# ScalarE prologue: squared-sum statistic of the first weight block, with a DRAM round trip that broadcasts it across partitions

A Trainium2 kernel in raw Bass, reviewed for correctness before it was run.

## The reference

~~~python
import numpy as np
import jax
import jax.numpy as jnp
def _softmax(x, axis=-1):
    return jax.nn.softmax(x, axis=axis)
def _gelu(x):
    return jax.nn.gelu(x, approximate=True)
def _silu(x):
    return jax.nn.silu(x)
def _sigmoid(x):
    return jax.nn.sigmoid(x)
def _layernorm(x, axis=-1, eps=1e-05):
    m = jnp.mean(x, axis=axis, keepdims=True)
    v = jnp.var(x, axis=axis, keepdims=True)
    return (x - m) / jnp.sqrt(v + eps)
def _scatter_add(tgt, idx, src, axis=0):
    return tgt.at[idx].add(src)
def _segment_sum(src, seg, n):
    return jax.ops.segment_sum(src, seg, n)
kernel_name = 'mk_metaformer_d1_conv_nchw128_r2_fd9990'
def setup_inputs(seed: int=0):
    np.random.seed(seed)
    _w = jnp.asarray
    def _rec_inputs():
        import jax
        import jax.numpy as jnp
        _gk = jax.random.key(seed)
        x = -0.0001142 + 0.9999 * jax.random.normal(jax.random.fold_in(_gk, 1), (16, 64, 36, 100), jnp.float32)
        return x
    x = _rec_inputs()
    def _L0_conv_setup():
        import jax, jax.numpy as jnp
        import numpy as np
        B, C, H, W = (16, 64, 36, 100)
        K, PAD = (9, 4)
        def conv1d(x, w):
            return jax.lax.conv_general_dilated(x, w, window_strides=(1,), padding=[(PAD, PAD)], dimension_numbers=('NCH', 'OIH', 'NCH'))
        def sweep_fwd(seq, w):
            def step(carry, row):
                new = row + jax.nn.relu(conv1d(carry, w))
                return (new, new)
            _, out = jax.lax.scan(step, seq[0], seq[1:])
            return jnp.concatenate([seq[:1], out], axis=0)
        def sweep_bwd(seq, w):
            rev = seq[::-1]
            def step(carry, row):
                new = row + jax.nn.relu(conv1d(carry, w))
                return (new, new)
            _, out = jax.lax.scan(step, rev[0], rev[1:-1])
            return jnp.concatenate([seq[:1], out[::-1], seq[-1:]], axis=0)
        key = jax.random.key(seed)
        kx, kd, ku, kr, kl = jax.random.split(key, 5)
        s = 0.03
        return {'x': jax.random.normal(kx, (B, C, H, W), jnp.float32), 'w_d': jax.random.normal(kd, (C, C, 1, K), jnp.float32) * s, 'w_u': jax.random.normal(ku, (C, C, 1, K), jnp.float32) * s, 'w_r': jax.random.normal(kr, (C, C, K, 1), jnp.float32) * s, 'w_l': jax.random.normal(kl, (C, C, K, 1), jnp.float32) * s}
    _L0_conv_all = _L0_conv_setup()
    _L0_conv_in = {k: v for k, v in _L0_conv_all.items() if k in ('w_d', 'w_u', 'w_r', 'w_l')}
    del _L0_conv_all
    def _L0_ffn_setup():
        import jax, jax.numpy as jnp
        import numpy as np
        B, N, D, C, E, K = (8, 4096, 64, 64, 8, 2)
        key = jax.random.key(seed)
        k0, k1, k2 = jax.random.split(key, 3)
        x = jax.random.normal(k0, (B, N, D), dtype=jnp.float32)
        router_w = jax.random.normal(k1, (D, E), dtype=jnp.float32) * 0.05
        router_b = jnp.zeros((E,), dtype=jnp.float32)
        expert_w = jax.random.normal(k2, (E, D, C), dtype=jnp.float32) * (1.0 / np.sqrt(D))
        expert_b = jnp.zeros((E, C), dtype=jnp.float32)
        return {'x': x, 'router_w': router_w, 'router_b': router_b, 'expert_w': expert_w, 'expert_b': expert_b}
    _L0_ffn_all = _L0_ffn_setup()
    _L0_ffn_in = {k: v for k, v in _L0_ffn_all.items() if k in ('router_w', 'router_b', 'expert_w', 'expert_b')}
    del _L0_ffn_all
    return {'x': x, 'L0_conv_w_d': _L0_conv_in['w_d'], 'L0_conv_w_u': _L0_conv_in['w_u'], 'L0_conv_w_r': _L0_conv_in['w_r'], 'L0_conv_w_l': _L0_conv_in['w_l'], 'L0_ffn_router_w': _L0_ffn_in['router_w'], 'L0_ffn_router_b': _L0_ffn_in['router_b'], 'L0_ffn_expert_w': _L0_ffn_in['expert_w'], 'L0_ffn_expert_b': _L0_ffn_in['expert_b']}
def reference(x, L0_conv_w_d, L0_conv_w_u, L0_conv_w_r, L0_conv_w_l, L0_ffn_router_w, L0_ffn_router_b, L0_ffn_expert_w, L0_ffn_expert_b):
    import jax
    import jax.numpy as jnp
    def _L0_conv_ref(x, w_d, w_u, w_r, w_l):
        import jax, jax.numpy as jnp
        import numpy as np
        B, C, H, W = (16, 64, 36, 100)
        K, PAD = (9, 4)
        def conv1d(x, w):
            return jax.lax.conv_general_dilated(x, w, window_strides=(1,), padding=[(PAD, PAD)], dimension_numbers=('NCH', 'OIH', 'NCH'))
        def sweep_fwd(seq, w):
            def step(carry, row):
                new = row + jax.nn.relu(conv1d(carry, w))
                return (new, new)
            _, out = jax.lax.scan(step, seq[0], seq[1:])
            return jnp.concatenate([seq[:1], out], axis=0)
        def sweep_bwd(seq, w):
            rev = seq[::-1]
            def step(carry, row):
                new = row + jax.nn.relu(conv1d(carry, w))
                return (new, new)
            _, out = jax.lax.scan(step, rev[0], rev[1:-1])
            return jnp.concatenate([seq[:1], out[::-1], seq[-1:]], axis=0)
        wd = w_d[:, :, 0, :]
        wu = w_u[:, :, 0, :]
        wr = w_r[:, :, :, 0]
        wl = w_l[:, :, :, 0]
        rows = jnp.transpose(x, (2, 0, 1, 3))
        rows = sweep_fwd(rows, wd)
        rows = sweep_bwd(rows, wu)
        x = jnp.transpose(rows, (1, 2, 0, 3))
        cols = jnp.transpose(x, (3, 0, 1, 2))
        cols = sweep_fwd(cols, wr)
        cols = sweep_bwd(cols, wl)
        return jnp.transpose(cols, (1, 2, 3, 0))
    def _L0_ffn_ref(x, router_w, router_b, expert_w, expert_b):
        import jax, jax.numpy as jnp
        import numpy as np
        B, N, D, C, E, K = (8, 4096, 64, 64, 8, 2)
        router_probs = jax.nn.softmax(x @ router_w + router_b, axis=-1)
        top_p, top_i = jax.lax.top_k(router_probs, K)
        top_p = top_p / jnp.sum(top_p, axis=-1, keepdims=True)
        expert_out = jnp.einsum('bnd,edc->bnec', x, expert_w) + expert_b
        gathered = jnp.take_along_axis(expert_out, top_i[..., None], axis=2)
        return jnp.einsum('bnk,bnkc->bnc', top_p, gathered)
    def _gn(v, G=32, eps=1e-05):
        B_, C_, H_, W_ = v.shape
        g = v.reshape(B_, G, C_ // G, H_, W_)
        m = jnp.mean(g, axis=(2, 3, 4), keepdims=True)
        s = jnp.var(g, axis=(2, 3, 4), keepdims=True)
        return ((g - m) / jnp.sqrt(s + eps)).reshape(v.shape)
    def _ln_c(v, eps=1e-06):
        m = jnp.mean(v, axis=1, keepdims=True)
        s = jnp.var(v, axis=1, keepdims=True)
        return (v - m) / jnp.sqrt(s + eps)
    def _ln_t(v, eps=1e-05):
        m = jnp.mean(v, axis=-1, keepdims=True)
        s = jnp.var(v, axis=-1, keepdims=True)
        return (v - m) / jnp.sqrt(s + eps)
    def _to_tokens(v):
        B_, C_, H_, W_ = v.shape
        return v.reshape(B_, C_, H_ * W_).transpose(0, 2, 1)
    def _from_tokens(t, like):
        B_, C_, H_, W_ = like.shape
        return t.transpose(0, 2, 1).reshape(B_, C_, H_, W_)
    x = x + _L0_conv_ref(_ln_c(x), L0_conv_w_d, L0_conv_w_u, L0_conv_w_r, L0_conv_w_l)
    t = _to_tokens(x)
    t = t + _L0_ffn_ref(_ln_t(t), L0_ffn_router_w, L0_ffn_router_b, L0_ffn_expert_w, L0_ffn_expert_b)
    x = _from_tokens(t, x)
    return x
_drawn_inputs = setup_inputs
def setup_inputs(seed=0):
    import zlib
    import numpy as np
    out = dict(_drawn_inputs(seed))
    spreads = {'L0_ffn_router_b': (0.0, 0.1), 'L0_ffn_expert_b': (0.0, 0.368)}
    factors = {}
    for name, (base, spread) in spreads.items():
        noise = np.random.default_rng([zlib.crc32(name.encode()), seed]).standard_normal(out[name].shape)
        drawn = base * np.exp(spread * noise) if base else spread * noise
        out[name] = jnp.asarray(drawn.astype(out[name].dtype))
    for name, factor in factors.items():
        out[name] = (out[name] * factor).astype(out[name].dtype)
    return out
~~~

## The kernel before

This version passed the check below.

Parts that the change does not touch are left out, as marked.

~~~python
from contextlib import ExitStack
import concourse.bass as bass
from concourse import mybir
F32 = mybir.dt.float32
F32R = mybir.dt.float32r
ALU = mybir.AluOpType
ACT = mybir.ActivationFunctionType
AX = mybir.AxisListType
def metaformer_kernel(nc, x, x_col, w_d, w_u, w_r, w_l, router_w, router_b, expert_w, expert_b, out):
    HP, P, G, W, BG = out.shape
    B, C, H = G * BG, P // 2, 2 * HP
    E = expert_w.shape[0]
    WP = W // 2
    SH = w_d.shape[1]
    SHIFTS = [0, -1, 1, -2, 2]
    REG = B * W
    NV, NH = BG * WP, HP * BG
    CH = 4
    NC = REG // CH
    TN = 128
    TILES = -(-REG // TN)
    TAIL = REG - (TILES - 1) * TN
    NG = TILES * 2
    TC = 3
    NCK = -(-TILES // TC)
    TOKS = TILES * TN
    CLW = P + 2 * E
    BIG = 1.0e30
    ctx = ExitStack()
    with ctx:
        def sb(name, shape, dt=F32):
            return ctx.enter_context(nc.sbuf_tensor(name, shape, dt))
        def sem(name):
            return ctx.enter_context(nc.semaphore(name))
        act_buf = sb("act_buf", [P, HP * REG])
        rows = act_buf[:, :].rearrange("p (h g n) -> p h g n", h=H, g=G)
        cols = act_buf[:, :].rearrange("p (j g w b) -> p j g w b", j=HP, g=G, w=W)
        x_in = sb("x_in", [P, 2, CH, NC])
        COLS = 5
        NBLK = W // COLS
        x_blk = x_in[:, :, :, :].rearrange("p s c n -> p s (c n)")[:, :, 0:COLS * REG * HP // W].rearrange(
            "p s (i g j b) -> p s i g j b", i=COLS, g=G, j=HP)
        parts = sb("parts", [P, 2 * 2 * TOKS], F32R)
        nwv = SH * P
        vw = parts[:, 0:4 * nwv].rearrange("p (k l s m) -> p k l s m", k=2, l=2, s=SH)
        carry = parts[:, 4 * nwv:4 * nwv + 2 * G * NV].rearrange("p (l g n) -> p l g n", l=2, g=G)
        tok = parts[:, :].rearrange("p (s l n) -> p s l n", s=2, l=2)
        NSM = NG * E
        scratch = sb("scratch", [P, 2 * E * P + 6 * NSM])
        raw_w = scratch[:, 0:2 * nwv].rearrange("p (k s m) -> p k s m", k=2, s=SH)
        new_row = scratch[:, 0:2 * 2 * G * NV].rearrange("p (a q g n) -> p a q g n", a=2, q=2, g=G)
        sm = scratch[:, 2 * E * P:].rearrange("p (k n e) -> p k n e", k=6, e=E)
        logit, hit, first = (sm[:, k] for k in range(3))
        gate = [sm[:, 3], sm[:, 4]]
        raw_logit = sm[:, 5]
        xt = x_in[:, :, :, :].rearrange("p s c n -> p (s c n)")
        tl = xt[:, 0:NCK * TC * CLW].rearrange("p (b t n) -> p b t n", b=NCK, t=TC)
        sqt = xt[:, NCK * TC * CLW:TC * (NCK * CLW + 2 * P)].rearrange("p (b t n) -> p b t n", b=2, t=TC)
        stat = sb("stat", [P, 3, 2, 2 * TC])
        late = sb("late", [P, SH * 2 * P])
        hw = late[:, 0:2 * nwv].rearrange("p (k s m) -> p k s m", k=2, s=SH)
        more = sb("more", [P, E * P])
        x_parts = sb("x_parts", [P, 2, 2, NC], F32R)
        sq_parts = parts[:, 2 * 2 * TOKS - 2 * 2 * NC:].rearrange("p (b l n) -> p b l n", b=2, l=2)
        early = act_buf[:, (HP - 8) * REG:(HP - 8) * REG + 3 * 4 * NC].rearrange("p (k b n) -> p k b n", k=3, b=4)
        kbuf = sb("kbuf", [P, G, HP, BG])
        spare = sb("spare", [P, 3 * 2 * NC])
        sq, lnv, rstd = (spare[:, 2 * NC * k:2 * NC * (k + 1)].rearrange("p (b n) -> p b n", b=2) for k in range(3))
        gated = [scratch[:, 0:E * P], scratch[:, E * P:2 * E * P], late[:, 0:E * P], more[:, :],
                 spare[:, 0:E * P], spare[:, E * P:2 * E * P]]
        gated = [g.rearrange("p (e m) -> p e m", e=E) for g in gated]
        ident = sb("ident", [P, P])
        mean_w = sb("mean_w", [P, P])
        cl_w = sb("cl_w", [P, CLW])
        center_w = cl_w[:, 0:P]
        mean_r = sb("mean_r", [P, P], F32R)
        center_r = sb("center_r", [P, P], F32R)
        eps_c = sb("eps_c", [P, 3])
        rank_w = sb("rank_w", [P, NG, E])
        ew = sb("ew", [P, E * C + E])
        eb = sb("eb", [P, E * C + E])
        em = sb("em", [P, 2, E * C], F32R)
        best = sb("best", [P, 3, NG])
        twin = [ctx.enter_context(nc.psum_tensor(f"twin{i}", [P, 2, 512], F32)) for i in range(4)]
        banks = [twin[i // 2][:, i % 2] for i in range(8)]
        CONV = [0, 1]
        CEN, VAR = [2, 3], [4, 5]
        CEN0, VAR0 = [2, 3, 6, 7], [4, 5]
        FRONT = CH + 2
        SUMS, LOG, CTB = [4, 5], 6, 7
        PREP = [6, 7]
        FILL_CT, FILL_TB = [7, 0, 1, 2, 3], [4, 5, 7, 4, 5]
        ACT_TILES = (9, 11, 12)
        COPY_TILES = (0, 6, 7, 8, 10)
        TERMS = [(0, 0), (0, 1), (1, 0)]
        LAG = 3
        SEQ = 2 * TILES
        QUAD = 4
        GROUPS = -(-TILES // QUAD)
        def act_gates(j, p):
            tiles = ACT_TILES + COPY_TILES
            return len(tiles) * j + sum(a <= p for a in tiles)
        bias_row = banks[LOG][:, 2 * NSM + 3 * NG:2 * NSM + 3 * NG + E]
        def stage_of(k):
            k = k % SEQ
            return k if k < 6 else (k - 6) % 5
        def stage(slot, p):
            return gated[stage_of(TILES * slot + p)]
        def stage_age(slot, p):
            k = TILES * slot + p
            return next(d for d in range(1, SEQ + 1) if stage_of(k - d) == stage_of(k))
        def tiles_of(c):
            return range(TC * c, min(TC * (c + 1), TILES))
        def later(n):
            return not isinstance(n, int) or n > 0
        NCST = 4 + E + 3 + 1
        SMN = 17
        GAP_STEP = 8
        EX_STEP = 12
        TURN_AT = [(0, 0), (1, 1), (2, 1), (3, 1), (4, 1)]
        COPY_AT = [(0, 0), (1, 0), (2, 1), (3, 1), (4, 1)]
        VAR_AT = [(0, 0), (2, 0), (3, 0), (3, 2), (4, 2)]
        INV_AT = [(2, 1), (3, 1), (4, 0), (5, 1), (6, 0)]
        SCALE_AT = [(2, 0), (3, 0), (4, 0), (4, 0), (4, 0)]
        BACK_AT = [(5, 1), (7, 0), (7, 1), (9, 0), (11, 0)]
        HIGH_AT = [(6, 0), (6, 1), (8, 0), (8, 1), (10, 1)]
        LOW_AT = [(5, 2), (7, 0), (7, 2), (9, 0), (11, 0)]
        STEP_AT = [(6, 2), (7, 1), (7, 1), (8, 0), (8, 0), (8, 1), (9, 0), (10, 0), (10, 2), (11, 0), (11, 0), (11, 1), (11, 1), (12, 0), (12, 1), (12, 1), (12, 2)]
        EXP_AT = (10, 1)
        def at(table, p, place):
            return [c for c, when in enumerate(table) if when == (p, place)]
        s_wd = sem("s_wd")
        s_wu = sem("s_wu")
        s_wcol = sem("s_wcol")
        s_eraw = sem("s_eraw")
        s_x = [[sem(f"s_x{slot}{g}") for g in range(G)] for slot in range(2)]
        s_id0 = sem("s_id0")
        s_id = sem("s_id")
        s_cst = sem("s_cst")
        s_wh = sem("s_wh")
        s_wv = sem("s_wv")
        s_cmean = sem("s_cmean")
        s_em = sem("s_em")
        s_cr = sem("s_cr")
        s_row0 = sem("s_row0")
        s_xp = sem("s_xp")
        s_sqa = sem("s_sqa")
        s_sqb = sem("s_sqb")
        s_d = sem("s_d")
        s_sq = sem("s_sq")
        s_v = sem("s_v")
        s_ln = sem("s_ln")
        s_r = sem("s_r")
        s_xn = sem("s_xn")
        s_h = [sem(f"s_h{g}") for g in range(G)]
        s_l = [sem(f"s_l{g}") for g in range(G)]
        s_mm = [sem(f"s_mm{g}") for g in range(G)]
        s_new = [sem(f"s_new{g}") for g in range(G)]
        s_trv = sem("s_trv")
        s_tra = sem("s_tra")
        s_k = [sem(f"s_k{g}") for g in range(G)]
        s_hm = [sem(f"s_hm{g}") for g in range(G)]
        s_xc = [sem("s_xc0"), sem("s_xc1")]
        s_cb = [sem(f"s_cb{g}") for g in range(G)]
        s_ct = sem("s_ct")
        s_sq2 = sem("s_sq2")
        s_cp = sem("s_cp")
        s_vr = sem("s_vr")
        s_ln2 = sem("s_ln2")
        s_r2 = sem("s_r2")
        s_xn2 = sem("s_xn2")
        s_tb = sem("s_tb")
        s_th = sem("s_th")
        s_tl = sem("s_tl")
        s_sm = sem("s_sm")
        s_ex = sem("s_ex")
        s_p = sem("s_p")
        s_g = sem("s_g")
        s_ga = sem("s_ga")
        s_ps = sem("s_ps")
        s_y = sem("s_y")
        s_o = sem("s_o")
        s_out = sem("s_out")
        block = ctx.enter_context(nc.Block())
        def halves(slot):
            return x_in[:, slot].rearrange("p (g a) n -> p g (a n)", g=G)
        @block.sync
        def _(sp):
            def load(j, slot):
                for g in range(G):
                    sp.dma_start(halves(slot)[:, g], x[j, :, g]).then_inc(s_x[slot][g], 16)
            load(0, 0)
            load(1, 1)
            sp.dma_start(raw_w[:, 1], w_u).then_inc(s_wu, 16)
            sp.dma_start(hw[:, 0], w_r).then_inc(s_wcol, 16)
            sp.dma_start(hw[:, 1], w_l).then_inc(s_wcol, 16)
            for q in range(2):
                half = slice(q * C, (q + 1) * C)
                sp.dma_start(ew[half, 0:E * C].rearrange("p (e c) -> p e c", e=E),
                              expert_w.rearrange("e d c -> d e c")).then_inc(s_eraw, 16)
                sp.dma_start(ew[half, E * C:], router_w).then_inc(s_eraw, 16)
            sp.dma_start(eb[:, 0:E * C],
                          expert_b.rearrange("(o e) c -> o (e c)", o=1).broadcast_to([P, E * C])).then_inc(s_eraw, 16)
            sp.dma_start(eb[:, E * C:], router_b.rearrange("(o e) -> o e", o=1).broadcast_to([P, E])).then_inc(s_eraw, 16)
            with sp.Fori(1, HP // 2) as i:
                for slot in range(2):
                    sp.wait_ge(s_d, 2 * CH * i - CH + CH * slot)
                    load(2 * i + slot, slot)
            def load_columns(k, slot):
                sp.dma_start(x_in[:, slot].rearrange("p c n -> p (c n)")[:, 0:COLS * REG * HP // W], x_col[k]).then_inc(s_xc[slot], 16)
            for slot in range(2):
                sp.wait_ge(s_d, CH * (HP - 1 + slot))
                load_columns(slot, slot)
            with sp.Fori(1, NBLK // 2) as i:
                for slot in range(2):
                    for g in range(G):
                        sp.wait_ge(s_cb[g], W + 2 * COLS * (i - 1) + COLS * (slot + 1) - 1)
                    load_columns(2 * i + slot, slot)
            def store(j):
                sp.wait_ge(s_o, 2 + GROUPS * (j + 1))
                for g in range(G):
                    sp.dma_start(out[j, :, g], cols[:, j, g]).then_inc(s_out, 16)
            with sp.Fori(0, HP) as j:
                store(j)
            sp.wait_ge(s_out, HP * 32)
        @block.gpsimd
        def _(pool):
            nc.gpsimd.memset(ident[:, :], 0.0).then_inc(s_id0, 1)
            pool.wait_ge(s_id0, 1)
            nc.gpsimd.affine_select(out=ident[:, :], in_=ident[:, :], compare_op=ALU.not_equal, fill=1.0,
                                    base=0, pattern=[[-1, P]], channel_multiplier=1).then_inc(s_id, 1)
            zero = eps_c[:, 2:3]
            def split_x(slot, c, n, b):
                m = n - FRONT
                src = x_in[:, slot, c]
                pool.wait_ge(s_d, n - 1)
                nc.gpsimd.tensor_tensor(x_parts[:, b, 0], src, zero.to_broadcast([P, NC]), ALU.add).then_inc(s_xp, 1)
                pool.wait_ge(s_xp, 2 * m + 1)
                nc.gpsimd.tensor_tensor(x_parts[:, b, 1], src, x_parts[:, b, 0].bitcast(F32), ALU.subtract).then_inc(s_xp, 1)
            pool.wait_ge(s_cst, NCST)
            for c in range(FRONT - CH, CH):
                pool.wait_ge(s_x[1][c // 2], 16)
                split_x(1, c, CH + c, c % 2)
            with pool.Fori(1, HP // 2) as i:
                for slot in range(2):
                    for c in range(CH):
                        pool.wait_ge(s_x[slot][c // 2], 16 * (i + 1))
                        split_x(slot, c, CH * (2 * i + slot) + c, c % 2)
            def copy_back(u, i, slot, w):
                for g in range(G):
                    pool.wait_ge(s_k[g], u + 1)
                    nc.gpsimd.tensor_tensor(cols[:, :, g, w], kbuf[:, g], x_blk[:, slot, i, g], ALU.add).then_inc(s_cb[g], 1)
            def columns(k, slot, visit, count=COLS):
                pool.wait_ge(s_xc[slot], 16 * visit)
                for i in range(count):
                    copy_back(k * COLS + (W - 1 + i), i, slot, k * -COLS + (W - 1 - i))
            for slot in range(2):
                columns(slot, slot, 1)
            with pool.Fori(1, NBLK // 2 - 1) as k:
                for slot in range(2):
                    columns(2 * k + slot, slot, k + 1)
            columns(NBLK - 2, 0, NBLK // 2)
            columns(NBLK - 1, 1, NBLK // 2, COLS - 1)
            for g in range(G):
                t = cols[:, :, g, 0]
                nc.gpsimd.tensor_tensor(t, t, x_blk[:, 1, COLS - 1, g], ALU.add).then_inc(s_cb[g], 1)
            def pair_sums(j, slot, p):
                pool.wait_ge(s_g, TILES * j + p + 1)
                if p in ACT_TILES + COPY_TILES:
                    pool.wait_ge(s_ga, act_gates(j, p))
                buf = stage(slot, p)
                if p in COPY_TILES:
                    odd = buf[:, :, C:P]
                    scl = gate[slot][:, 2 * p + 1].unsqueeze(2).to_broadcast([P, E, C])
                    nc.gpsimd.tensor_tensor(odd, odd, scl, ALU.mult).then_inc(s_ps, 1)
                    return
                nc.gpsimd.tensor_tensor(buf[:, 0:4], buf[:, 0:4], buf[:, 4:8], ALU.add).then_inc(s_ps, 1)
            def scale_tokens(j, slot, c):
                n, b, k = NCK * j + c, (slot + c) % 2, len(tiles_of(c))
                inv = stat[:, 2, b, 0:2 * k].rearrange("p (t q) -> p t q", q=2).unsqueeze(3)
                lg = raw_logit[:, 2 * TC * c:2 * TC * c + 2 * k].rearrange("p (t q) e -> p t q e", q=2)
                xl = tl[:, c, 0:k, P:].rearrange("p t (q e) -> p t q e", q=2)
                xn = tl[:, c, 0:k, 0:P].rearrange("p t (q c) -> p t q c", q=2)
                pool.wait_ge(s_cp, n + 1)
                pool.wait_ge(s_r2, n + 1)
                if c == 0 and later(j):
                    pool.wait_ge(s_sm, SMN * (j - 1) + 1)
                nc.gpsimd.tensor_tensor(lg, xl, inv.to_broadcast([P, k, 2, E]), ALU.mult)
                nc.gpsimd.tensor_tensor(xn, xn, inv.to_broadcast([P, k, 2, C]), ALU.mult).then_inc(s_xn2, 1)
            def region(j, slot, now):
                for p in range(TILES):
                    for place in range(2):
                        if place == 1:
                            pair_sums(j, slot, p)
                        if now is not None:
                            for c in at(SCALE_AT, p, place):
                                scale_tokens(now, 1 - slot, c)
            for c in range(NCK):
                scale_tokens(0, 0, c)
            region(0, 0, 1)
            with pool.Fori(1, HP // 2 - 1) as i:
                region(2 * i - 1, 1, 2 * i)
                region(2 * i, 0, 2 * i + 1)
            region(HP - 3, 1, HP - 2)
            region(HP - 2, 0, HP - 1)
            region(HP - 1, 1, None)
        @block.scalar
        def _(act):
            act.dma_start(raw_w[:, 0], w_d).then_inc(s_wd, 16)
            nc.scalar.preload_act_table_set("natural_log_exp_and_others")
            def square(n, b):
                act.wait_ge(s_d, n + 1)
                for dst in (sq_parts[:, b, 0], sq[:, b]):
                    act.activation(dst, banks[CEN[b]][:, 0:NC], ACT.Square).then_inc(s_sqa, 1)
            def inv_std(n, b):
                act.wait_ge(s_v, n + 1)
                act.wait_ge(s_xn, n + 1)
                act.activation(lnv[:, b], banks[VAR[b]][:, 0:NC], ACT.Ln, bias=eps_c[:, 0:1]).then_inc(s_ln, 1)
                act.wait_ge(s_ln, n + 1)
                act.activation(rstd[:, b], lnv[:, b], ACT.Exp, scale=-0.5).then_inc(s_r, 1)
            def first_rows(g):
                act.wait_ge(s_row0, 2 * (g + 1))
                act.activation(carry[:, 0, g], rows[:, 0, g], ACT.Copy).then_inc(s_h[g], 1)
            act.wait_ge(s_cst, NCST)
            act.wait_ge(s_wd, 16)
            act.activation(vw[:, 0, 0], raw_w[:, 0], ACT.Copy).then_inc(s_wh, 1)
            def square_front(k):
                act.wait_ge(s_d, k + 1)
                act.activation(early[:, 0, k % 4], banks[CEN0[k % 4]][:, 0:NC], ACT.Square).then_inc(s_sq, 1)
            def inv_std_front(k):
                act.wait_ge(s_v, k + 1)
                if k >= 4:
                    act.wait_ge(s_xn, k - 1)
                act.activation(early[:, 1, k % 4], banks[VAR0[k % 2]][:, 0:NC], ACT.Ln, bias=eps_c[:, 0:1]).then_inc(s_ln, 1)
                act.wait_ge(s_ln, k + 1)
                act.activation(early[:, 2, k % 4], early[:, 1, k % 4], ACT.Exp, scale=-0.5).then_inc(s_r, 1)
            for k in range(CH + 1):
                if k < CH:
                    square_front(k)
                if k >= 1:
                    inv_std_front(k - 1)
                if k in (2, 4):
                    first_rows(k // 2 - 1)
            for k in range(CH, FRONT):
                square_front(k)
                inv_std_front(k)
            def down_round(t, g):
                act.wait_ge(s_new[g], t)
                act.activation(carry[:, 0, g], rows[:, t, g], ACT.Copy).then_inc(s_h[g], 1)
            def down_pair(i, norm=(0, 1, 2, 3)):
                for m in range(CH):
                    if m in norm:
                        square(CH * i + FRONT + m, m % 2)
                    down_round(2 * i + 1 + m // G, m % G)
                    if m in norm:
                        inv_std(CH * i + FRONT + m, m % 2)
            down_pair(0)
            down_pair(1)
            act.wait_ge(s_wu, 16)
            act.activation(vw[:, 1, 0], raw_w[:, 1], ACT.Copy).then_inc(s_wh, 1)
            with act.Fori(1, (HP - 2) // 2) as i:
                for u in range(2):
                    down_pair(2 * i + u)
            down_pair(HP - 2, (0, 1))
            for g in range(G):
                down_round(H - 1, g)
            def round_row(t, par, q):
                for g in range(G):
                    act.wait_ge(s_new[g], t)
                    act.activation(carry[:, 0, g], new_row[:, par, q, g], ACT.Copy).then_inc(s_h[g], 1)
            def move_cross(j, par):
                for g in range(G):
                    for q in range(2):
                        dst = cols[q * C:(q + 1) * C, j, g].rearrange("p (w a) b -> p w a b", a=2)[:, :, 1 - q]
                        src = new_row[(1 - q) * C:(2 - q) * C, par, q, g].rearrange("p (w b) -> p w b", b=BG)
                        act.activation(dst, src, ACT.Copy).then_inc(s_tra, 1)
            round_row(H, 1, 0)
            act.wait_ge(s_trv, G)
            move_cross(HP - 1, 1)
            with act.Fori(0, (HP - 2) // 2) as i:
                for par in range(2):
                    t = 4 * i + 2 * par + H + 1
                    round_row(t, par, 1)
                    round_row(t + 1, par, 0)
                    move_cross(HP - 2 - par - 2 * i, par)
            round_row(2 * H - 3, 0, 1)
            for g in range(G):
                act.wait_ge(s_new[g], 2 * H - 2)
            move_cross(0, 0)
            def copy_back(u, w):
                for g in range(G):
                    act.wait_ge(s_k[g], u + 1)
                    act.activation(cols[:, :, g, w], kbuf[:, g], ACT.Copy).then_inc(s_cb[g], 1)
            with act.Fori(1, W - 1) as u:
                copy_back(u, u)
            def copy_tokens(j, slot, c, bank=CTB):
                n, b, k = NCK * j + c, (slot + c) % 2, len(tiles_of(c))
                src = banks[bank][:, 0:TC * CLW].rearrange("p (t n) -> p t n", t=TC)[:, 0:k]
                act.wait_ge(s_ct, n + 1)
                if later(n - 1):
                    act.wait_ge(s_vr, n - 1)
                if later(j):
                    act.wait_ge(s_tb, n - NCK + 1)
                act.activation(sqt[:, b, 0:k], src[:, :, 0:P], ACT.Square).then_inc(s_sq2, 1)
                act.activation(tl[:, c, 0:k], src, ACT.Copy).then_inc(s_cp, 1)
            def inv_std_tokens(j, slot, c):
                n, b, k = NCK * j + c, (slot + c) % 2, len(tiles_of(c))
                act.wait_ge(s_vr, n + 1)
                if later(n - 1):
                    act.wait_ge(s_xn2, n - 1)
                act.activation(stat[:, 1, b, 0:2 * k], stat[:, 0, b, 0:2 * k], ACT.Ln, bias=eps_c[:, 1:2], scale=1.0 / C).then_inc(s_ln2, 1)
                act.wait_ge(s_ln2, n + 1)
                act.activation(stat[:, 2, b, 0:2 * k], stat[:, 1, b, 0:2 * k], ACT.Exp, scale=-0.5).then_inc(s_r2, 1)
            def first_part(j, slot, c, bank=CTB):
                n, k = NCK * j + c, len(tiles_of(c))
                act.wait_ge(s_tb, n + 1)
                if c == 0 and later(j - 1):
                    act.wait_ge(s_p, TILES * (j - 1))
                act.activation(tok[:, slot, 0, TC * TN * c:TC * TN * c + TN * k], banks[bank][:, 0:TN * k],
                               ACT.Identity, bias=1.0).then_inc(s_th, 1)
            def exponential(j):
                act.wait_ge(s_sm, SMN * j + GAP_STEP)
                act.activation(best[:, 1], best[:, 0], ACT.Exp).then_inc(s_ex, 1)
            def gate_odd(j, slot, p):
                n = TILES * j + p
                act.wait_ge(s_sm, SMN * (j + 1))
                if later(n - stage_age(slot, p) + 1):
                    act.wait_ge(s_y, n - stage_age(slot, p) + 1)
                act.wait_ge(s_p, n + 1)
                if p in COPY_TILES:
                    src = twin[(TILES * slot + p) % 2][:, 1, :].rearrange("p (e c) -> p e c", e=E)
                    act.activation(stage(slot, p)[:, :, C:P], src, ACT.Copy).then_inc(s_ga, 1)
                    return
                for e in range(E):
                    last = act.activation(stage(slot, p)[:, e, C:P], twin[(TILES * slot + p) % 2][:, 1, e * C:(e + 1) * C],
                                          ACT.Copy, scale=gate[slot][:, 2 * p + 1, e:e + 1])
                last.then_inc(s_ga, 1)
            def region(j, slot, now):
                for p in range(TILES):
                    for place in range(2):
                        if place == 1 and p in ACT_TILES + COPY_TILES:
                            gate_odd(j, slot, p)
                        if now is not None:
                            if EXP_AT == (p, place):
                                exponential(now)
                            for c in at(HIGH_AT, p, place):
                                first_part(now, 1 - slot, c)
                            for c in at(INV_AT, p, place):
                                inv_std_tokens(now, 1 - slot, c)
                            for c in at(COPY_AT, p, place):
                                copy_tokens(now, 1 - slot, c)
            for c in range(NCK + 2):
                if c < NCK:
                    copy_tokens(0, 0, c, FILL_CT[c])
                if 1 <= c <= NCK:
                    inv_std_tokens(0, 0, c - 1)
                if c >= 2:
                    first_part(0, 0, c - 2, FILL_TB[c - 2])
            exponential(0)
            region(0, 0, 1)
            with act.Fori(1, HP // 2 - 1) as i:
                region(2 * i - 1, 1, 2 * i)
                region(2 * i, 0, 2 * i + 1)
            region(HP - 3, 1, HP - 2)
            region(HP - 2, 0, HP - 1)
            region(HP - 1, 1, None)
        @block.vector
        def _(dve):
            nc.vector.memset(best[:, :, :], 0.0).then_inc(s_xn, 2)
            nc.vector.memset(lnv[:, 0, 0:1], 0.0).then_inc(s_o, 2)
            nc.vector.memset(lnv[:, 0, 1:2], 0.0).then_inc(s_tra, 1)
            for g in range(G):
                nc.vector.memset(lnv[:, 1, g:g + 1], 0.0).then_inc(s_cb[g], 1)
            for q in range(2):
                for a in range(2):
                    nc.vector.memset(mean_w[q * C:(q + 1) * C, a * C:(a + 1) * C],
                                     1.0 / C if a == q else 0.0).then_inc(s_cst, 1)
            for e in range(E):
                nc.vector.memset(rank_w[:, :, e], float(E - e)).then_inc(s_cst, 1)
            nc.vector.memset(eps_c[:, 0:1], 1.0e-6).then_inc(s_cst, 1)
            nc.vector.memset(eps_c[:, 1:2], 1.0e-5).then_inc(s_cst, 1)
            nc.vector.memset(eps_c[:, 2:3], 0.0).then_inc(s_cst, 1)
            dve.wait_ge(s_id, 1)
            dve.wait_ge(s_cst, 4)
            nc.vector.tensor_tensor(center_w[:, :], ident[:, :], mean_w[:, :], ALU.subtract).then_inc(s_cst, 1)
            dve.wait_ge(s_cst, NCST)
            nc.vector.tensor_copy(mean_r[:, :], mean_w[:, :]).then_inc(s_cr, 1)
            nc.vector.tensor_copy(center_r[:, :], center_w[:, :]).then_inc(s_cr, 1)
            def low_weights(k):
                dve.wait_ge(s_wh, k + 1)
                nc.vector.tensor_tensor(vw[:, k, 1], raw_w[:, k], vw[:, k, 0].bitcast(F32), ALU.subtract).then_inc(s_wv, 1)
            def normalise_row(n, j, c, q, centred, inv):
                g, a = c // 2, c % 2
                half = slice(q * C, (q + 1) * C)
                dve.wait_ge(s_r, n + 1)
                return nc.vector.tensor_tensor(rows[a * C:(a + 1) * C, 2 * j + q, g], centred[half], inv[half], ALU.mult)
            def normalise_rows(n, b, j, c):
                for q in range(2):
                    last = normalise_row(n, j, c, q, banks[CEN[b]][:, 0:NC], rstd[:, b])
                last.then_inc(s_xn, 1)
            def normalise_front(k, q):
                return normalise_row(k, k // CH, k % CH, q, banks[CEN0[k % 4]][:, 0:NC], early[:, 2, k % 4])
            low_weights(0)
            for g in range(G):
                for k in range(2 * g, 2 * g + 2):
                    normalise_front(k, 0).then_inc(s_row0, 1)
                dve.wait_ge(s_h[g], 1)
                nc.vector.tensor_tensor(carry[:, 1, g], rows[:, 0, g], carry[:, 0, g].bitcast(F32),
                                        ALU.subtract).then_inc(s_l[g], 1)
            for k in range(CH):
                normalise_front(k, 1).then_inc(s_xn, 1)
            for k in range(CH, FRONT):
                normalise_front(k, 0)
                normalise_front(k, 1).then_inc(s_xn, 1)
            def down_step(t, g, between):
                row = rows[:, t, g]
                dve.wait_ge(s_mm[g], t)
                nc.vector.scalar_tensor_tensor(row, banks[CONV[g]][:, 0:NV], 0.0, row, ALU.max, ALU.add).then_inc(s_new[g], 1)
                between()
                dve.wait_ge(s_h[g], t + 1)
                nc.vector.tensor_tensor(carry[:, 1, g], row, carry[:, 0, g].bitcast(F32), ALU.subtract).then_inc(s_l[g], 1)
            def down_pair(i, norm=(0, 1, 2, 3), finish=(0, 1, 2, 3)):
                for m in range(CH):
                    def between():
                        if m in norm:
                            dve.wait_ge(s_sqa, 2 * (CH * i + m + 1))
# ... lines 527 to 575 left out
            PM = 2 * G
# ... lines 577 to 602 left out
            for g in range(G):
                nc.vector.tensor_copy(kbuf[:, g], cols[:, :, g, 0]).then_inc(s_k[g], 1)
            def col_step(u, w):
                for g in range(G):
                    dve.wait_ge(s_hm[g], u)
                    dve.wait_ge(s_cb[g], u)
                    nc.vector.scalar_tensor_tensor(kbuf[:, g], banks[CONV[g]][:, 0:NH].rearrange("p (j b) -> p j b", j=HP), 0.0,
                                                   cols[:, :, g, w], ALU.max, ALU.add).then_inc(s_k[g], 1)
            with dve.Fori(1, W) as u:
# ... lines 612 to 726 left out
        def _(pe):
# ... lines 728 to 766 left out
            def variance_front(k):
                pe.wait_ge(s_sq, k + 1)
                if k >= 2:
                    pe.wait_ge(s_ln, k - 1)
                mm(banks[VAR0[k % 2]][:, 0:NC], mean_w[:, :], early[:, 0, k % 4],
                   start=True, stop=True).then_inc(s_v, 1)
            def down_pair(i, norm=(0, 1, 2, 3), finish=(0, 1, 2, 3)):
# ... lines 774 to 800 left out
            pe.wait_ge(s_eraw, 6 * 16)
            mm(banks[PREP[0]][:, 0:E * C], mean_w[:, :], ew[:, 0:E * C], start=True, stop=True)
            mm(banks[PREP[1]][:, 0:E], mean_w[:, :], ew[:, E * C:], start=True, stop=True).then_inc(s_cmean, 1)
            with pe.Fori(2, HP - 2) as i:
                down_pair(i)
# ... lines 806 to 812 left out
            def col_step(u, k):
                for g in range(G):
                    pe.wait_ge(s_k[g], u)
                    for si, s in enumerate(SHIFTS):
                        lo, hi = max(0, -s), min(HP, HP - s)
                        last = mm(banks[CONV[g]][:, lo * BG:hi * BG], hw[:, k, si],
                                  kbuf[:, g, lo + s:hi + s].rearrange("p j b -> p (j b)"),
                                  start=si == 0, stop=si == SH - 1)
                    last.then_inc(s_hm[g], 1)
# ... lines 822 to 914 left out
_INS = ['x', 'x_col', 'L0_conv_w_d', 'L0_conv_w_u', 'L0_conv_w_r', 'L0_conv_w_l',
        'L0_ffn_router_w', 'L0_ffn_router_b', 'L0_ffn_expert_w', 'L0_ffn_expert_b']
GROUPS_OF_BATCH = 2
# ... lines 918 to 940 left out
def kernel(**inputs):
# ... lines 942 to 947 left out
    for name in _INS:
# ... lines 949 to 956 left out
        args.append(nc.dram_tensor(name, a.shape, mybir.dt.from_np(a.dtype), kind="ExternalInput").ap())
    b, c, h, w = shape
    laid = [h // 2, 2 * c, GROUPS_OF_BATCH, w, b // GROUPS_OF_BATCH]
    args.append(nc.dram_tensor("result", laid, F32, kind="ExternalOutput").ap())
# ... lines 961 to 964 left out
~~~

## The change

Before the first weight conversion, ScalarE squares a 64-column slice of the loaded `w_d` weights twice, with a per-partition bias, and collects a row sum each time through `accum_out`. The two sums per partition go out to a small DRAM tensor `t_ss`. The first 64 rows then come back as one 128-element line broadcast over 64 partitions. Scratch is borrowed from `more`, `spare` and `kbuf`, which the main pipeline needs only later, and one new semaphore `s_tq` sequences the steps.

~~~diff
--- before.py
+++ after.py
@@ -129,8 +129,9 @@
         EXP_AT = (10, 1)
         def at(table, p, place):
             return [c for c, when in enumerate(table) if when == (p, place)]
         s_wd = sem("s_wd")
+        s_tq = sem("s_tq")
         s_wu = sem("s_wu")
         s_wcol = sem("s_wcol")
         s_eraw = sem("s_eraw")
         s_x = [[sem(f"s_x{slot}{g}") for g in range(G)] for slot in range(2)]
@@ -322,8 +323,16 @@
                 act.wait_ge(s_row0, 2 * (g + 1))
                 act.activation(carry[:, 0, g], rows[:, 0, g], ACT.Copy).then_inc(s_h[g], 1)
             act.wait_ge(s_cst, NCST)
             act.wait_ge(s_wd, 16)
+            t_ss = nc.dram_tensor("t_ss", [2, 128, 2], F32).ap()
+            act.activation(more[:, 0:64], raw_w[:, 0, 0, 0:64], ACT.Square, bias=mean_w[:, 0:1], accum_out=spare[:, 2000:2001])
+            act.activation(more[:, 64:128], raw_w[:, 0, 0, 0:64], ACT.Square, bias=mean_w[:, 0:1], accum_out=spare[:, 2001:2002]).then_inc(s_tq, 1)
+            act.wait_ge(s_tq, 1)
+            act.dma_start(t_ss[0], spare[:, 2000:2002]).then_inc(s_tq, 16)
+            act.wait_ge(s_tq, 17)
+            act.dma_start(kbuf[0:64, 0, 0:16, 0:8].rearrange("p a b -> p (a b)"), t_ss[0, 0:64].rearrange("(o p) a -> o (p a)", o=1).broadcast_to([64, 128])).then_inc(s_tq, 16)
+            act.wait_ge(s_tq, 33)
             act.activation(vw[:, 0, 0], raw_w[:, 0], ACT.Copy).then_inc(s_wh, 1)
             def square_front(k):
                 act.wait_ge(s_d, k + 1)
                 act.activation(early[:, 0, k % 4], banks[CEN0[k % 4]][:, 0:NC], ACT.Square).then_inc(s_sq, 1)
~~~

## The check

The check is the build for the chip, then a run in the instruction-level simulator with its race detector on. The run must end, and the outputs must be finite and agree with the reference within bounds. The ways it can end:

A. it passes
B. a data race: two accesses to the same memory (SBUF, PSUM or DRAM) that nothing orders, a PSUM bank conflict among them
C. a semaphore race: a wait that different increments can meet, or an increment or clear that is not ordered with a wait and can change what the wait sees
D. deadlock or hang: instructions wait on each other for ever, whether the build finds the cycle, the simulator stops, or the run times out
E. NaN or inf turns up in an output or on the way
F. wrong values: finite, but they differ from the reference by more than the check allows
G. a read of memory that was never written or still holds another tile's data, or an access out of bounds
H. the build refuses the kernel: no space, an operand or instruction that the hardware rules do not allow, or a check of the builder such as low-precision accumulation
I. the chip stops the program with an error

## The review, before the run

All added instructions sit in ScalarE's straight-line prologue and run once. None is inside a loop.

**Semaphore `s_tq`.**
- Its increments are +1 from the second activation, +16 from the store and +16 from the load.
- The waits are 1, 17 and 33, each placed after its own increment and before the next is issued. The running totals are 1, 17 and 33, so each wait needs every increment issued so far and no later one can satisfy it.
- All waits are on the engine that issues the work, so no cycle with another engine arises.
- The unusual point is that one semaphore takes both engine and DMA increments. The Trainium skill's page on DMA advises a dedicated semaphore that is zero at first DMA use, with waits at multiples of 16. Here it holds 1 when the store starts. The arithmetic is still exact, so only a strict tool check on mixed use would object. This is the place that deserves the least trust.

**`raw_w[:, 0, 0, 0:64]`.** It is written by the `w_d` DMA and guarded by `act.wait_ge(s_wd, 16)`. Two reads are added. The later reuse of `scratch` as `new_row` comes far behind the `s_wh` increment.

**`mean_w[:, 0:1]` as bias.** It is written by VectorE memsets counted in `s_cst`. NCST = 4+8+3+1 = 16, and ScalarE waits for it. The column holds 1/64 or 0, so it is finite.

**`spare[:, 2000:2002]`.**
- `spare` has 2400 columns and `rstd` starts at 1600, so this is `rstd[:, 1, 0:2]`.
- The early VectorE memsets through `lnv` hit columns 800, 801, 1200 and 1201, so there is no overlap.
- The first activation has no increment, but ScalarE is an in-order queue and the second one's increment covers it. The kernel already relies on this in `gate_odd`, through `last.then_inc(s_ga, 1)`.
- ScalarE next writes `rstd[:, 1]` in `inv_std`, after `act.wait_ge(s_tq, 17)` has retired the DMA read.

**`more[:, 0:128]`.** It is `gated[3]`, first needed in the token phase. In the code shown, nothing touches it earlier. VectorE orders itself behind ScalarE at its first `low_weights(0)`, which waits on `s_wh`, and that increment now follows all the new work. Any VectorE use in the omitted lines after that point is ordered too.

**`kbuf[0:64, 0, 0:16, 0:8]`.** The DMA write is complete at `s_tq` 33, before the `s_wh` increment. VectorE later overwrites all of `kbuf[:, g]` with `tensor_copy(kbuf[:, g], cols[:, :, g, 0])` before the column steps read it. The borrowed values therefore never reach an output.

**`t_ss`.** Row block 0 is written whole as [128, 2], and only `t_ss[0, 0:64]` is read, after the wait for 17. The unwritten `t_ss[1]` is never read. The same-queue DMA read after write is thus ordered by a completion semaphore, as it must be.

**Shapes.** `t_ss[0, 0:64]` becomes [1, 128] and broadcasts to [64, 128]. The destination is 16·8 = 128 contiguous elements on 64 partitions. The rearrange and broadcast form copies the existing `expert_b` load. HP = 18 and BG = 8, so the slice is in bounds.

**Operands and space.** `Square` and an AP bias are both used elsewhere under the preloaded table set. `accum_out` targets a [128, 1] fp32 column. No SBUF or PSUM is added, and only one semaphore joins roughly 63. `dram_tensor` without `kind` must default to an internal tensor.

**Numerics.** The output path is unchanged: `vw[:, 0, 0]` still comes from an untouched `raw_w[:, 0]`. The sums are of small squared weights, so they are finite.

**Deadlock.** ScalarE only starts later. Nothing it waits for in the prologue depends on its own later signals.

Chances: A 88%, B 3%, C 3%, D 1%, E 1%, F 1%, G 1%, H 2%, I 0%.

Forecast: A

## The result

The version passed the check.

## An earlier try

An earlier version of this change read memory that it had not written, or went out of bounds:

~~~text
RuntimeError: Attempt to read data for sbuf tensor spare (id: 15) accessed memory that's partially uninitialized
~~~

From that version to this one:

~~~diff
--- before.py
+++ after.py
@@ -319,19 +319,20 @@
                 act.activation(lnv[:, b], banks[VAR[b]][:, 0:NC], ACT.Ln, bias=eps_c[:, 0:1]).then_inc(s_ln, 1)
                 act.wait_ge(s_ln, n + 1)
                 act.activation(rstd[:, b], lnv[:, b], ACT.Exp, scale=-0.5).then_inc(s_r, 1)
             def first_rows(g):
                 act.wait_ge(s_row0, 2 * (g + 1))
                 act.activation(carry[:, 0, g], rows[:, 0, g], ACT.Copy).then_inc(s_h[g], 1)
             act.wait_ge(s_cst, NCST)
             act.wait_ge(s_wd, 16)
             t_ss = nc.dram_tensor("t_ss", [2, 128, 2], F32).ap()
-            act.activation(more[:, 0:64], raw_w[:, 0, 0, 0:64], ACT.Square, bias=mean_w[:, 0:1], accum_out=spare[:, 2000:2001]).then_inc(s_tq, 1)
+            act.activation(more[:, 0:64], raw_w[:, 0, 0, 0:64], ACT.Square, bias=mean_w[:, 0:1], accum_out=spare[:, 2000:2001])
+            act.activation(more[:, 64:128], raw_w[:, 0, 0, 0:64], ACT.Square, bias=mean_w[:, 0:1], accum_out=spare[:, 2001:2002]).then_inc(s_tq, 1)
             act.wait_ge(s_tq, 1)
             act.dma_start(t_ss[0], spare[:, 2000:2002]).then_inc(s_tq, 16)
             act.wait_ge(s_tq, 17)
             act.dma_start(kbuf[0:64, 0, 0:16, 0:8].rearrange("p a b -> p (a b)"), t_ss[0, 0:64].rearrange("(o p) a -> o (p a)", o=1).broadcast_to([64, 128])).then_inc(s_tq, 16)
             act.wait_ge(s_tq, 33)
             act.activation(vw[:, 0, 0], raw_w[:, 0], ACT.Copy).then_inc(s_wh, 1)
             def square_front(k):
                 act.wait_ge(s_d, k + 1)
                 act.activation(early[:, 0, k % 4], banks[CEN0[k % 4]][:, 0:NC], ACT.Square).then_inc(s_sq, 1)
~~~

## Which parts matter

Each of these was run through the same check:

- the change without its part at lines 326 to 326 (from `act.activation(vw[:, 0, 0], raw_w[:, 0], ACT.Copy).then_inc(s_wh, 1)`) of the kernel before: passed the check

## Why

The added code runs once in ScalarE's prologue, and its result never reaches the output. It therefore had to avoid unwritten memory, leave its borrowed buffers before their owners use them, and end.

**Written bytes in `spare`.** This is the place the runs decide. The store `act.dma_start(t_ss[0], spare[:, 2000:2002])` reads two columns. In the earlier try only `accum_out=spare[:, 2000:2001]` existed, and the run stopped with "accessed memory that's partially uninitialized" on `spare`. The only difference in the passing version is the second activation with `accum_out=spare[:, 2001:2002]`, and the move of the increment onto it. The early VectorE memsets through `lnv` cannot fill the gap. With `NC` = 400, `lnv` starts at column 800 and `rstd` at 1600, so those memsets touch columns 800, 801, 1200 and 1201.

**Order of the store behind both sums.** `act.wait_ge(s_tq, 1)` waits for the second activation's increment. The first carries none and is covered because ScalarE's queue is in order. The race detector accepted this. Had the increment stayed on the first activation, the store could have started before column 2001 was written. That variant was not run.

**The DRAM round trip.** The load reads what the store wrote, on the same queue. `act.wait_ge(s_tq, 17)` stands between them and needs the store's full 16 on top of the first 1. The Trainium skill's page on DMA bandwidth and descriptors says that a shared queue does not order such a pair, and only the completion semaphore does. Dropping the wait would leave a race on `t_ss` and a possible read of unwritten DRAM; not run. `t_ss[1]` is never written, but it is never read either.

**Leaving `kbuf`.** `act.wait_ge(s_tq, 33)` comes before `act.activation(vw[:, 0, 0], raw_w[:, 0], ACT.Copy).then_inc(s_wh, 1)`. VectorE's `low_weights(0)` waits on `s_wh`, so its later `tensor_copy(kbuf[:, g], cols[:, :, g, 0])` is behind the load. That copy rewrites all of `kbuf[:, g]` before the column steps read it. No other line waits for the load, so without the wait for 33 the load and the copy would be unordered; not run.

**Leaving `spare` and `more`.** ScalarE writes `rstd[:, 1]`, which starts at column 2000, only after the wait for 17 has retired the store. `more` is a later staging buffer. The first `s_wh` increment, which `low_weights(0)` waits for, places VectorE's later work behind both activations.

**Semaphore counts.** The totals are 1, 17 and 33. Each wait needs every increment issued so far, and the next is issued only afterwards. All of them are on ScalarE, so no other engine is drawn into a cycle.

**What the evidence does not settle.** The run with the prologue part left out keeps only the unused `s_tq`. Its pass shows that the extra semaphore is harmless and says nothing about the waits. No run removed a single wait. The sums in `t_ss` are compared with nothing, so the pass does not show that they are right.

## On a chip

The DMA page's advice is one dedicated semaphore, zero at first DMA use and waited on at multiples of 16; `s_tq` stands at 1 when its first DMA starts, and nothing shown tells whether a chip run minds. The first activation's accumulator output is fenced only by the second's completion; this rests on the in-order ScalarE queue that the PSUM page states, and no chip run is shown.

## The review in hindsight

The forecast was right. The deciding steps were the running totals 1, 17 and 33, each wait standing before the next increment, and the observation that the `s_wh` increment "now follows all the new work", which closes `kbuf` and `more` against VectorE.

There is one real gap. For `spare[:, 2000:2002]` the review checked overlap with the `lnv` memsets, the missing increment on the first activation and the later reuse as `rstd`. It did not say that the store's two columns are each written, one by each `accum_out`. The earlier try failed exactly there. Matching `2000:2001` and `2001:2002` against the read `2000:2002` closes it from the code alone. The review did make this check for `t_ss`, where it noted that the unwritten half is never read.

It placed least trust in the mixed engine and DMA increments on `s_tq`. The simulator accepted them.

## What to carry to other kernels

When a store or load is added over borrowed scratch, match its read range column by column against the writes that precede it; one unwritten column of two stopped the earlier try here. When a DMA reads what another DMA wrote, look for a wait on the first one's full completion count, since sharing a queue does not order them. A passing check does not show that a value which never reaches an output is right, so a side result needs its own comparison.
